# A change to a kernel

A Trainium2 kernel in raw Bass. Each change is traced through the code before it is run; then its result is given, and at the end why.

## The inputs

From the reference program:

~~~python
kernel_name = 'mk_gps_d1_gnn_r32_d4ed6f'
~~~

The reference program's inputs, by name, type and shape:

~~~text
x: float32 [3125, 256]
src: int32 [50000]
dst: int32 [50000]
L0_gnn_Wq: float32 [256, 256]
L0_gnn_bq: float32 [256]
L0_gnn_Wk: float32 [256, 256]
L0_gnn_bk: float32 [256]
L0_gnn_Wv: float32 [256, 256]
L0_gnn_bv: float32 [256]
L0_gnn_Wskip: float32 [256, 256]
L0_gnn_bskip: float32 [256]
L0_gnn_gamma: float32 [256]
L0_gnn_beta: float32 [256]
L0_mix_Wq: float32 [4, 256, 256]
L0_mix_Wk: float32 [4, 256, 256]
L0_mix_Wv: float32 [4, 256, 256]
L0_mix_Wo: float32 [4, 256, 256]
L0_mix_bo: float32 [4, 256]
L0_mix_ln1_g: float32 [4, 256]
L0_mix_ln1_b: float32 [4, 256]
L0_mix_W1: float32 [4, 256, 1024]
L0_mix_b1: float32 [4, 1024]
L0_mix_W2: float32 [4, 1024, 256]
L0_mix_b2: float32 [4, 256]
L0_mix_ln2_g: float32 [4, 256]
L0_mix_ln2_b: float32 [4, 256]
L0_ffn_attention_mask: float32 [8, 1, 1, 128]
L0_ffn_wr: float32 [256, 1]
L0_ffn_br: float32 [1]
L0_ffn_w1: float32 [256, 1024]
L0_ffn_b1: float32 [1024]
L0_ffn_w2: float32 [1024, 256]
L0_ffn_b2: float32 [256]
~~~

## The kernel

This version passes the check below. Parts that the changes do not touch are left out, as marked.

~~~python
import concourse.bass as bass
from concourse import mybir
from contextlib import ExitStack
F32 = mybir.dt.float32
I32 = mybir.dt.int32
ALU = mybir.AluOpType
ACT = mybir.ActivationFunctionType
AX = mybir.AxisListType
N, E, HID, HEADS, LAYERS, FF = 3125, 50000, 256, 8, 4, 1024
DH = HID // HEADS
P = 125
NT = N // P
G = 5
NG = NT // G
C = HID // 128
KC = FF // 128
EPP = E // P
T = 5
NB = EPP // T
VW = DH + 1
AW = HEADS * VW
TW = AW + HEADS
W7 = T + 2
KVW = HID + AW
NO_RUN = E
BIG = 1e30
EPS = 1e-5
GNN_SCALE = float(DH) ** -0.5
MIX_SCALE = float(DH) ** -0.25
CONSTS = 4 + 4
KEPT = max(1, int(0.5 * N)) - 1
RSQRT_SEED = float(0x5F3759DF)
class Order:
    def __init__(self, engine, sem):
        self.engine, self.sem, self.base, self.n = engine, sem, 0, 0
    def mark(self, instruction):
        self.n += 1
        instruction.then_inc(self.sem, 1)
        return self.n
    def need(self, n):
        self.engine.wait_ge(self.sem, self.base + n)
    def link(self, instruction):
        self.need(self.mark(instruction))
def gps_kernel(nc, A, out):
    ctx = ExitStack()
    with ctx:
        def sb(name, shape, dt=F32):
            return ctx.enter_context(nc.sbuf_tensor(name, shape, dt))
        def sem(name):
            return ctx.enter_context(nc.semaphore(name))
        def dram(name, shape):
            return nc.dram_tensor(name, shape, F32, kind="Internal").ap()
# ... lines 53 to 65 left out
        KV = sb("KV", [P, 2, T, KVW])
        QWB = sb("QWB", [P, N])
        ring = QWB[:, 0:G * HID].rearrange("p (j f) -> p j f", j=G)
        Q = QWB[:, 0:2 * T * HID].rearrange("p (k t f) -> p k t f", k=2, t=T)
        S = sb("S", [P, 2, T, TW])
# ... lines 71 to 99 left out
        w_qkv = sb("w_qkv", [128, C, 3 * HID])
        w_o = sb("w_o", [128, C, HID])
# ... lines 102 to 109 left out
        bo_b = sb("bo_b", [DH, HID])
# ... lines 111 to 121 left out
        mv = sb("mv", [P, NT, 2])
        mvs = sb("mvs", [P, G, 2])
        rstd = sb("rstd", [P, NT])
# ... lines 125 to 136 left out
        BD = sb("BD", [128, C, 128])
        BDT = sb("BDT", [128, C, 128])
# ... lines 139 to 159 left out
        bank = [ctx.enter_context(nc.psum_tensor(f"bank{i}", [128, 512], F32)) for i in range(8)]
        def psT(j):
            return bank[j % 2][:, 0:C * P].rearrange("p (c n) -> p c n", c=C)
        def psQ(j):
            return bank[2 + j % 2][0:P, 0:HID]
        def psKV(j):
            return bank[4 + j % 2][0:P, :]
        def psQK(j):
            return bank[2 + j % 2][0:P, :]
        def psVS(j):
            return bank[4 + j % 2][0:P, :]
        def psY(j):
            return bank[6 + j % 2][0:P, 0:HID]
        def psH(j, half):
            return bank[2 + 2 * (j % 2) + half][:, 0:4 * P].rearrange("p (k n) -> p k n", k=4)
        def psC(c):
            return bank[2 + c][:, 0:129]
        def psB(j):
            return bank[2 + j % 2][0:P, 0:AW]
        psX, psM = bank[7], bank[4]
        s_x, s_dst, s_idx, s_wg, s_const = [sem(f"x_loaded{g}") for g in range(NG)], sem("destinations_loaded"), sem("sources_loaded"), sem("gnn_weights_loaded"), sem("constants_loaded")
        s_wqkv, s_wo, s_w1, s_w2 = sem("wqkv_loaded"), sem("wo_loaded"), sem("w1_loaded"), sem("w2_loaded")
# ... lines 182 to 184 left out
        xh_ready, pt_done, hT_ready = sem("xh_ready"), sem("transposed_plus_5"), sem("hT_ready_plus_2")
        xh_copied = sem("xh_copied_plus_5")
        gp_done, gp_free, gp_stored = sem("gnn_products_done"), sem("gnn_products_read_plus_2"), sem("gnn_rows_stored_plus_1")
        skip_st = sem("skips_stored_plus_1")
        mix_start = sem("value_ones_set")
        d_f, d_st, d_b, d_row = sem("destinations_ready"), sem("destinations_stored"), sem("firsts_spread"), sem("node_partitions_ready")
        d_in, d_used, d_ok = [sem(f"destinations_gathered{j}") for j in range(G)], sem("destinations_used_plus_1"), sem("run_ends_ready")
# ... lines 192 to 200 left out
        ctx_done, bd_ok, bdt, bdt_ok, m_done, m_ok = (sem("context_done_plus_1"), sem("context_scaled"), sem("context_transposed"),
                                                      sem("contextT_read"), sem("M_done"), sem("M_read_plus_1"))
        at_done, at_free = sem("attention_done"), sem("attention_read_plus_2")
        q_ok = sem("query_sums_ready")
        ln1_ok, ln2_ok, b2_ok = sem("layer_norm_1_ready_by_group"), sem("layer_norm_2_ready"), sem("b2_added")
        h_done, hg_ok, y_done, y_free = sem("hidden_done"), sem("gelu_done_plus_1"), sem("ffn_done"), sem("ffn_read_plus_2")
        hd_in, hd_used = sem("first_runs_loaded"), sem("boundary_ready")
        b_t, b_k, b_m, b_f, b_d, b_e = sem("keys_transposed"), sem("keys_ready"), sem("maxima_found"), sem("maxima_transposed"), sem("factor_logits_ready"), sem("factors_ready")
# ... lines 209 to 211 left out
        f_pre, f_gelu, f_xmx = sem("gnn_out_ready_plus_1"), sem("gnn_gelu_done"), sem("residuals_added")
# ... lines 213 to 221 left out
        skip_v = skip_d.rearrange("(n p) f -> p n f", p=P)
        xn_v = xn_d.rearrange("(n p) f -> p n f", p=P)
        log_v = log[0:E, :].rearrange("(p t) f -> p t f", p=P)
        def row(v):
            return v.rearrange("(a n) -> a n", a=1)
        PER_LAYER = 3 * NT
        def w_a(L, i):
            return L * PER_LAYER + i + NT
        def w_c1(L, i):
            return L * PER_LAYER + i + 2 * NT
        def w_c2(L, i):
            return L * PER_LAYER + i + 3 * NT
        def w_f(i):
            return i + NT + LAYERS * PER_LAYER
        def settle(engine):
            engine.sem_inc(waited, 1)
        def groups(engine, body):
            with engine.Fori(0, NG - 1) as g:
                body(g, False)
            body(NG - 1, True)
        block = ctx.enter_context(nc.Block())
        @block.sync
        def _(sp):
# ... lines 245 to 249 left out
            for i, b in enumerate(("L0_gnn_bq", "L0_gnn_bk", "L0_gnn_bv", "L0_gnn_bskip")):
                sp.dma_start(gnn_b[:, i * HID:(i + 1) * HID], row(A[b]).to_broadcast([P, HID])).then_inc(s_wg, 16)
            sp.dma_start(src_i[:, :], A["src"].rearrange("(p t) -> p t", p=P)).then_inc(s_idx, 16)
            sp.wait_ge(d_f, 1)
# ... lines 254 to 258 left out
            sp.dma_start(b1_ffn[:, :], A["L0_ffn_b1"].rearrange("(c k) -> k c", k=128), allow_slow_non_contiguous=True).then_inc(s_const, 16)
            sp.dma_start(b2_row[:, :], row(A["L0_ffn_b2"])).then_inc(s_const, 16)
            sp.dma_start(br_b[:, :], row(A["L0_ffn_br"]).to_broadcast([P, 1])).then_inc(s_const, 16)
            with sp.Fori(0, NG) as g:
                sp.wait_ge(gp_free, g * G + G + 2)
                settle(sp)
                sp.wait_ge(xh_copied, g * G + G + G)
                settle(sp)
                sp.dma_start(skip_v[:, bass.ds(g * G, G), :], ring[:, :, :]).then_inc(skip_st, 16)
                sp.dma_start(q_v[:, bass.ds(g * G, G), :], qe[:, bass.ds(g * G, G), :]).then_inc(gp_stored, 16)
                sp.dma_start(kv_v[:, bass.ds(g * G, G), 0:HID], kst[:, bass.ds(g * G, G), :]).then_inc(gp_stored, 16)
                sp.dma_start(kv_v[:, bass.ds(g * G, G), HID:KVW], vst[:, bass.ds(g * G, G), :]).then_inc(gp_stored, 16)
                sp.dma_start(xn_v[:, bass.ds(g * G, G), :], xm[:, bass.ds(g * G, G), :]).then_inc(gp_stored, 16)
            with sp.Fori(0, LAYERS) as L:
                sp.wait_ge(ctx_done, L + 1)
                for i, w in enumerate(("L0_mix_Wq", "L0_mix_Wk", "L0_mix_Wv")):
                    sp.dma_start(w_qkv[:, :, i * HID:(i + 1) * HID], A[w][bass.ds(L, 1), :, :].rearrange("l (c k) n -> k (l c) n", k=128)).then_inc(s_wqkv, 16)
                sp.wait_ge(m_ok, L + 1)
                sp.dma_start(w_o[:, :, :], A["L0_mix_Wo"][bass.ds(L, 1), :, :].rearrange("l (c k) n -> k (l c) n", k=128)).then_inc(s_wo, 16)
                sp.dma_start(bo_b[:, :], A["L0_mix_bo"][bass.ds(L, 1), :].to_broadcast([DH, HID])).then_inc(s_wo, 16)
                sp.wait_ge(gp_done, NT)
                sp.wait_ge(y_free, L * NT + 2)
                sp.dma_start(w_big[:, :, :], A["L0_mix_W1"][bass.ds(L, 1), :, :].rearrange("l (c k) n -> k (l c) n", k=128)).then_inc(s_w1, 16)
                sp.dma_start(w_down[:, :, :], A["L0_mix_W2"][bass.ds(L, 1), :, :].rearrange("l (c k) n -> k (l c) n", k=128)).then_inc(s_w2, 16)
                sp.dma_start(b2_b[:, :], A["L0_mix_b2"][bass.ds(L, 1), :].to_broadcast([P, HID])).then_inc(s_w2, 16)
            sp.wait_ge(ctx_done, LAYERS + 1)
            for i, v in enumerate(("L0_gnn_gamma", "L0_gnn_beta")):
                sp.dma_start(vecs[:, i, :], row(A[v]).to_broadcast([P, HID])).then_inc(s_vec, 16)
            sp.dma_start(vecs[:, 2, :], A["L0_ffn_wr"].rearrange("n a -> a n").to_broadcast([P, HID])).then_inc(s_vec, 16)
            sp.wait_ge(skip_st, 16 * NG + 1)
            sp.dma_start(kst[:, :, :], xn_v).then_inc(xn_in, 16)
            sp.dma_start(vst[:, :, 0:HID], skip_v).then_inc(skip_in, 16)
            sp.wait_ge(at_free, LAYERS * NT + 2)
            sp.dma_start(qe[:, :, :], x_v).then_inc(x_in, 16)
            sp.wait_ge(y_free, LAYERS * NT + 2)
            sp.dma_start(w_big[:, :, :], A["L0_ffn_w1"].rearrange("(c k) n -> k c n", k=128)).then_inc(s_w1, 16)
            sp.dma_start(w_down[:, :, :], A["L0_ffn_w2"].rearrange("(c k) n -> k c n", k=128)).then_inc(s_w2, 16)
            sp.wait_ge(w_ok, 1)
            sp.dma_start(w_d, wcol[:, :]).then_inc(w_st, 16)
            sp.wait_ge(w_st, 16)
            sp.dma_start(QWB[:, :], w_d.rearrange("p n -> (p n)").rearrange("(a f) -> a f", a=1).to_broadcast([P, N])).then_inc(w_b, 16)
            with sp.Fori(0, NG) as g:
                sp.wait_ge(o_ok, g + 1)
# ... lines 302 to 304 left out
        def _(gp):
# ... lines 306 to 317 left out
            def gather(b, k, between=None):
                gp.wait_ge(e_logits_used, b + 1)
                order.mark(gp.tensor_copy(idx[:, k, 0, :], src_i[:, bass.ds(b * T, T)]))
                order.link(gp.tensor_copy(idx[:, k, 1, :], dst_i[:, bass.ds(b * T, T)]))
                settle(gp)
                for t in range(T):
                    gp.indirect_dma_start(out=Q[:, k, t, :], out_offset=None, in_=q_tab,
                                          in_offset=bass.IndirectOffsetOnAxis(ap=idx[:, k, 1, t:t + 1], axis=0)).then_inc(e_gath[k], 16)
                if between:
                    between()
                gp.wait_ge(e_used, b + 1)
                settle(gp)
                for t in range(T):
                    gp.indirect_dma_start(out=KV[:, k, t, :], out_offset=None, in_=kv_tab,
                                          in_offset=bass.IndirectOffsetOnAxis(ap=idx[:, k, 0, t:t + 1], axis=0)).then_inc(e_gath[k], 16)
            def store(b, k):
                gp.wait_ge(e_state, b + 1)
                settle(gp)
                gp.dma_start(log_v[:, bass.ds(b * T, T), :], S[:, k, :, :]).then_inc(e_scat[k], 16)
            gp.wait_ge(d_st, 16)
            gp.wait_ge(d_row, 1)
            with gp.Fori(0, NG) as g:
                gp.wait_ge(d_used, g + 1)
                settle(gp)
                order.base, order.n = g, 0
# ... lines 343 to 350 left out
            gp.wait_ge(e_prep, 1)
            gp.wait_ge(gp_stored, 4 * 16 * NG + 1)
            gp.memset(vmix[:, :, :, 128:129], 1.0).then_inc(mix_start, 1)
            gp.wait_ge(d_ok, 1)
            gp.wait_ge(s_idx, 16)
            gather(0, 0)
            gather(1, 1)
            PER = 2 * 2
            start = order.n
            def turn(r, more=True, between=None):
                order.base, order.n = start + r * PER, 0
                for k in range(2):
                    if more:
                        gather(2 * r + 2 + k, k, between if k == 0 else None)
                    store(2 * r + k, k)
            def bias(L, g):
                gp.wait_ge(xh_ready, w_c2(L, g * G + G - 1) + 1)
                settle(gp)
                for j in range(G):
                    ins = gp.tensor_tensor(xm[:, g * G + j, :], xm[:, g * G + j, :], b2_b[:, :], ALU.add)
                ins.then_inc(b2_ok, 1)
            def layer(L, more):
                with gp.Fori(0, NG) as g:
                    turn(L * (2 * NG) + g)
                gp.wait_ge(q_ok, L + 1)
                settle(gp)
                gp.wait_ge(ctx_done, L + 2)
                settle(gp)
                with gp.Fori(0, NG) as g:
                    for j in range(G):
# ... lines 381 to 383 left out
                        gp.tensor_tensor(xh[:, j, :].rearrange("p (h d) -> p h d", d=DH), qe[:, i, :].rearrange("p (h d) -> p h d", d=DH),
                                         qsum[:, bass.ds(i * HEADS, HEADS)].unsqueeze(2).to_broadcast([P, HEADS, DH]), ALU.mult).then_inc(xh_ready, 1)
                gp.wait_ge(s_w2, L * 32 + 32)
                settle(gp)
# ... lines 388 to 395 left out
            order.base, order.n = 0, start + (NB // 2 - 1) * PER
            gp.wait_ge(ctx_done, LAYERS + 1)
            gp.iota(iota_row[:, :], pattern=[[1, P]], base=0, channel_multiplier=0, allow_small_or_imprecise_dtypes=True).then_inc(gn, 1)
            gp.affine_select(out=lower[:, :], in_=ones[0:P, 0:P], compare_op=ALU.is_gt, fill=0.0, base=0,
                             pattern=[[-1, P]], channel_multiplier=1).then_inc(gn, 1)
            for k in range(2):
                gp.wait_ge(e_scat[k], 16 + 16 * (NB // 2))
            gp.wait_ge(e_state, NB)
            gp.indirect_dma_start(out=hd[:, :], out_offset=None, in_=log,
                                  in_offset=bass.IndirectOffsetOnAxis(ap=end_i[:, NT:NT + 1], axis=0)).then_inc(hd_in, 16)
            base = order.n
# ... lines 407 to 417 left out
            gp.wait_ge(s_vec, 3 * 16)
            gp.wait_ge(y_free, LAYERS * NT + 2)
            with gp.Fori(0, NG) as g:
                order.base, order.n = base + NG + g, 0
                rows = qe[:, bass.ds(g * G, G), :]
                order.link(gp.tensor_tensor(rows, rows, xm[:, bass.ds(g * G, G), :], ALU.add))
                settle(gp)
                gp.tensor_tensor(rows, rows, vecs[:, 1:2, :].to_broadcast([P, G, HID]), ALU.add).then_inc(f_xmx, 1)
        @block.vector
        def _(v):
# ... lines 428 to 430 left out
            def enter(register, per):
                order.base, order.n = total[0] + register * per, 0
            def leave(turns, per):
                assert order.n == per, (order.n, per)
                total[0] += turns * per
                order.base, order.n = 0, total[0]
            def straight():
                total[0] = order.n
            def inv_std(n0, n):
                a, y, t = nr_v[:, 0:n], nr_i[:, 0:n].bitcast(F32), nr_t[:, 0:n]
                link(nc.vector.tensor_scalar(a, mv[:, bass.ds(n0, n), 1], EPS, None, ALU.add))
                link(nc.vector.tensor_scalar(nr_i[:, 0:n], nr_v[:, 0:n].bitcast(I32), -0.5, RSQRT_SEED, ALU.mult, ALU.add))
                for step in range(3):
                    link(nc.vector.tensor_tensor(t, y, y, ALU.mult))
                    link(nc.vector.tensor_tensor(t, t, a, ALU.mult))
                    link(nc.vector.tensor_scalar(t, t, -0.5, 1.5, ALU.mult, ALU.add))
                    link(nc.vector.tensor_tensor(rstd[:, bass.ds(n0, n)] if step == 2 else y, y, t, ALU.mult))
                link(nc.vector.scalar_tensor_tensor(out=nmr[:, bass.ds(n0, n)], in0=mv[:, bass.ds(n0, n), 0], scalar=-1.0,
                                                    in1=rstd[:, bass.ds(n0, n)], op0=ALU.mult, op1=ALU.mult))
            INV = 15
            v.sem_inc(pt_done, G)
            v.sem_inc(xh_copied, G)
            for s in (gp_stored, skip_st, hg_ok, ctx_done, m_ok, f_pre, d_used):
                v.sem_inc(s, 1)
            v.sem_inc(hT_ready, 2)
            v.sem_inc(gp_free, 2)
# ... lines 457 to 478 left out
            def aggregate(g):
                settle(v)
                for j in range(G):
                    n = mark(nc.vector.bn_aggr(mvs[:, j, :], bst[:, j, :]))
                need(n)
                settle(v)
                link(nc.vector.tensor_copy(mv[:, bass.ds(g * G, G), :], mvs[:, :, :]))
            def stats(g):
                for j in range(G):
                    n = mark(nc.vector.bn_stats(bst[:, j, :], xm[:, g * G + j, :]))
                need(n)
                aggregate(g)
# ... lines 491 to 496 left out
            def rows_of_x(i, j):
                v.wait_ge(pt_done, i + 1)
                v.wait_ge(xh_copied, i + 1)
                nc.vector.tensor_scalar(xh[:, j, :], xm[:, i, :], mv[:, i, 0:1], rstd[:, bass.ds(i, 1)],
                                        ALU.subtract, ALU.mult).then_inc(xh_ready, 1)
            for j in range(G):
                rows_of_x(j, j)
# ... lines 504 to 524 left out
            def gnn_group(g, last):
                enter(g, 2 * G)
                for j in range(G):
# ... lines 528 to 530 left out
                    nc.vector.tensor_tensor(kst[:, i, :], psQK(j)[:, HID:2 * HID], gnn_b[:, HID:2 * HID], ALU.add)
                    nc.vector.tensor_tensor(vgnn[:, i, :, 0:DH], psVS(j)[:, 0:HID].rearrange("p (h d) -> p h d", d=DH),
                                            gnn_b[:, 2 * HID:3 * HID].rearrange("p (h d) -> p h d", d=DH), ALU.add)
                    if j == 0:
                        v.wait_ge(skip_st, g * 16 + 1)
                    nc.vector.tensor_tensor(ring[:, j, :], psVS(j)[:, HID:2 * HID], gnn_b[:, 3 * HID:4 * HID], ALU.add).then_inc(gp_free, 1)
                    if not last:
                        rows_of_x(i + G, j)
# ... lines 539 to 544 left out
                v.sem_inc(d_used, 1)
            groups(v, gnn_group)
            leave(NG, 2 * G)
            link(nc.vector.tensor_scalar(part_f[:, :], part_f[:, :], float(EPP), -1.0 - NO_RUN, ALU.mult, ALU.add))
            link(nc.vector.tensor_tensor(end_f[:, 0:NT], part_f[:, :], upto[:, :], ALU.add))
            for t, op in ((own, ALU.is_gt), (firsts, ALU.is_lt)):
                link(nc.vector.scalar_tensor_tensor(out=end_f[:, 0:NT], in0=t[:, :], scalar=0.5, in1=end_f[:, 0:NT], op0=op, op1=ALU.mult))
            link(nc.vector.tensor_scalar(end_f[:, :], end_f[:, :], float(NO_RUN), None, ALU.add))
            link(nc.vector.tensor_copy(end_i[:, :], end_f[:, :]))
            v.sem_inc(d_ok, 1)
            v.wait_ge(xh_ready, NT)
            mark(nc.vector.memset(mv[:, :, 0], 0.0))
            link(nc.vector.tensor_tensor(mv[:, :, 1], mv[:, :, 1], rstd[:, :], ALU.mult))
            link(nc.vector.tensor_tensor(mv[:, :, 1], mv[:, :, 1], rstd[:, :], ALU.mult))
            straight()
            inv_std(0, NT)
            v.sem_inc(ln1_ok, NG)
            straight()
            def seven(t):
                return t.rearrange("p (h w) -> p h w", h=HEADS)
# ... lines 565 to 598 left out
            EDGE = 10 + T
            def edge_steps(turn):
                b = 2 * turn
                edge_logits(b, turn, 0)
                yield
                edge_sums(b, turn, 0)
                edge_logits(b + 1, turn, 1)
                yield
                edge_sums(b + 1, turn, 1)
                yield
            def residual(L, g, done, free, prepare=None):
                for j in range(G + 1):
                    i = g * G + j
                    if j < G:
                        v.wait_ge(done, L * NT + i + 1)
                        nc.vector.tensor_tensor(xm[:, i, :], psY(j), xm[:, i, :], ALU.add).then_inc(free, 1)
                        if prepare:
                            prepare(j)
                    if j:
                        v.wait_ge(free, L * NT + i - 1 + 3)
                        settle(v)
                        n = mark(nc.vector.bn_stats(bst[:, j - 1, :], xm[:, i - 1, :]))
                need(n)
                aggregate(g)
            def layer_a(L, g):
                edges = edge_steps(L * (2 * NG) + g)
                for j in range(G):
                    i = g * G + j
                    if j in (0, 2, 4):
                        next(edges)
                    ps = psQ(j).rearrange("p (h d) -> p h d", d=DH)
                    v.wait_ge(qk_done, L * NT + i + 1)
                    link(nc.vector.tensor_reduce(out=mx8[:, j, :], in_=ps, axis=AX.X, op=ALU.max))
                    nc.vector.tensor_tensor(qe[:, i, :].rearrange("p (h d) -> p h d", d=DH), ps,
                                            mx8[:, j, :].unsqueeze(2).to_broadcast([P, HEADS, DH]), ALU.subtract).then_inc(qsub, 1)
                    v.wait_ge(qk_act, L * NT + i + 3)
                    n = mark(nc.vector.tensor_tensor(kmx[:, :], kmx[:, :], kst[:, i, :], ALU.max))
                need(n)
            LA = 2 * G + 2 * EDGE
            assert NB == LAYERS * 2 * NG * 2
            with v.Fori(0, LAYERS) as L:
                LAYER = 1 + NG * LA + 4 + (NG + 1) + 12 + NG * (1 + 2 * G) + INV + NG * (1 + 2 * G + INV + 2 * EDGE)
                lbase = total[0] + L * LAYER
                used = [0]
                def part(register, per):
                    order.base, order.n = lbase + used[0] + register * per, 0
                def end_part(turns, per):
                    assert order.n == per, (order.n, per)
                    used[0] += turns * per
# ... lines 648 to 650 left out
                settle(v)
                v.wait_ge(gp_stored, 4 * 16 * NG + 1)
                with v.Fori(0, NG) as g:
                    part(g, LA)
# ... lines 655 to 684 left out
                part(0, 12)
                v.wait_ge(ctx_done, L + 2)
                for c in range(C):
                    n = mark(nc.vector.reciprocal(rS[:, c:c + 1], psC(c)[:, 128:129]))
# ... lines 689 to 699 left out
                link(nc.vector.tensor_tensor(m_sb[0:DH, 0, :], m_sb[0:DH, 0, :], bo_b[:, :], ALU.add))
                end_part(1, 12)
                v.sem_inc(m_ok, 1)
                PER = 1 + 2 * G
                with v.Fori(0, NG) as g:
                    part(g, PER)
                    residual(L, g, at_done, at_free)
                end_part(NG, PER)
                part(0, INV)
                inv_std(0, NT)
                v.sem_inc(ln2_ok, 1)
                end_part(1, INV)
                PER = 1 + 2 * G + INV + 2 * EDGE
                with v.Fori(0, NG) as g:
                    part(g, PER)
                    turn = L * (2 * NG) + NG + g
                    v.wait_ge(b2_ok, L * NG + g + 1)
                    settle(v)
                    def logits(j):
                        if j in (1, 3):
                            edge_logits(2 * turn + j // 2, turn, j // 2)
# ... lines 721 to 729 left out
            def node_onehots(g, j):
                for s in range(2):
                    n = mark(nc.vector.tensor_scalar(onehots[:, j, s, :], iota_row[:, :], key_tile[:, s, bass.ds(g * G + j, 1)], None, ALU.is_equal))
                need(n)
                v.sem_inc(oh_ok, 1)
# ... lines 735 to 775 left out
            rows_of = lambda t, g: t[:, bass.ds(g * G, G), 0:HID]
            def sums_group(g, last):
                for j in range(G):
                    v.wait_ge(f_run[j], g * 16 + 16)
# ... lines 780 to 786 left out
                link(nc.vector.reciprocal(s40[:, :], s40[:, :]))
                v.wait_ge(f_pre, g + 1)
                settle(v)
                link(nc.vector.tensor_tensor(mean.rearrange("p (x d) -> p x d", d=DH), heads(agg)[:, :, 0:DH],
                                             s40[:, :].unsqueeze(2).to_broadcast([P, G * HEADS, DH]), ALU.mult))
                nc.vector.tensor_tensor(rows_of(vst, g), rows_of(vst, g), mean.rearrange("p (j f) -> p j f", j=G), ALU.add).then_inc(f_pre, 1)
            def group_stats(g):
                settle(v)
                for j in range(G):
                    n = mark(nc.vector.bn_stats(bst[:, j, :], vst[:, g * G + j, 0:HID]))
                need(n)
                aggregate(g)
            def plus_x_group(g):
                v.wait_ge(f_gelu, g + 1)
                settle(v)
                link(nc.vector.tensor_tensor(rows_of(vst, g), rows_of(vst, g), rows_of(kst, g), ALU.add))
                group_stats(g)
            SUMS, PLUS = 2 * G + 3, 2 + 2 * G
# ... lines 805 to 822 left out
            def x1_group(g):
                v.wait_ge(y_normed, g * G + G)
                settle(v)
                link(nc.vector.tensor_tensor(rows_of(vst, g), rows_of(vst, g), vecs[:, 0:1, :].to_broadcast([P, G, HID]), ALU.mult))
                v.wait_ge(f_xmx, g + 1)
                settle(v)
                link(nc.vector.tensor_tensor(rows_of(vst, g), rows_of(vst, g), rows_of(qe, g), ALU.add))
                group_stats(g)
                inv_std(g * G, G)
                v.sem_inc(x1_norm, 1)
            def weights_group(g):
                for j in range(G):
                    i = g * G + j
                    n = mark(nc.vector.tensor_scalar(kst[:, i, :], vst[:, i, 0:HID], rstd[:, bass.ds(i, 1)], nmr[:, bass.ds(i, 1)],
                                                     ALU.mult, ALU.add))
                need(n)
                for j in range(G):
                    i = g * G + j
                    mark(nc.vector.scalar_tensor_tensor(out=dots[:, j, :], in0=kst[:, i, :], scalar=1.0, in1=vecs[:, 2, :],
                                                        op0=ALU.mult, op1=ALU.mult, accum_out=wcol[:, bass.ds(i, 1)]))
                link(nc.vector.tensor_tensor(rows_of(qe, g), rows_of(vst, g), rows_of(kst, g), ALU.add))
                v.sem_inc(xx_ok, 1)
# ... lines 845 to 880 left out
        def _(act):
            order = Order(act, act_order)
            def turned(w, j, gain, shift):
                act.wait_ge(pt_done, w + 1 + G)
                if gain is None:
                    nc.scalar.activation(hT[:, j % 3, :, :], psT(j), ACT.Copy).then_inc(hT_ready, 1)
                else:
                    nc.scalar.activation(hT[:, j % 3, 0, :], psT(j)[:, 0, :], ACT.Identity, scale=gain[0], bias=shift[0])
                    nc.scalar.activation(hT[:, j % 3, 1, :], psT(j)[:, 1, :], ACT.Identity, scale=gain[1], bias=shift[1]).then_inc(hT_ready, 1)
            def normalised(w, i, j):
                act.wait_ge(pt_done, w + 1)
                settle(act)
                nc.scalar.activation(xh[:, j, :], xm[:, i, :], ACT.Identity, scale=rstd[:, bass.ds(i, 1)],
                                     bias=nmr[:, bass.ds(i, 1)]).then_inc(xh_ready, 1)
            def hidden(h0, i, j, function, bias):
                for half in range(2):
                    act.wait_ge(h_done, h0 + i * 2 + half + 1)
                    for k in range(4):
                        ins = nc.scalar.activation(hg[:, j % 2, 4 * half + k, :], psH(j, half)[:, k, :], function,
                                                   bias=bias[:, 4 * half + k:4 * half + k + 1])
                    ins.then_inc(hg_ok, 1)
            with act.Fori(0, NG) as g:
                for j in range(G):
                    i = g * G + j
                    act.wait_ge(xh_ready, i + 1)
                    nc.scalar.activation(xm[:, i, :], xh[:, j, :], ACT.Copy).then_inc(xh_copied, 1)
                    turned(i, j, None, None)
            def edge_weights(turn, k):
                act.wait_ge(e_logit, 2 * turn + k + 1)
                nc.scalar.activation(E7[:, k, :], E7[:, k, :], ACT.Exp, scale=GNN_SCALE).then_inc(e_exp, 1)
            act.wait_ge(s_const, 16 * CONSTS)
            with act.Fori(0, LAYERS) as L:
                act.wait_ge(hg_ok, L * (2 * NT) + 1)
                settle(act)
                order.base, order.n = L * 3, 0
# ... lines 916 to 919 left out
                gain1, shift1, gain2, shift2 = ([cur[:, s, c:c + 1] for c in range(C)] for s in range(4))
                act.wait_ge(ln1_ok, L * NG + 1)
                settle(act)
                for j in range(G):
# ... lines 924 to 926 left out
                def projections(g, last):
                    if not last:
                        act.wait_ge(ln1_ok, L * NG + g + 2)
                        settle(act)
                    for j in range(G):
# ... lines 932 to 938 left out
                            normalised(w_a(L, i + G), i + G, j)
                        act.wait_ge(qsub, L * NT + i + 3)
                        nc.scalar.activation(qe[:, i, :], qe[:, i, :], ACT.Exp, scale=MIX_SCALE).then_inc(qexp, 1)
                        if j in (0, 2):
                            edge_weights(L * (2 * NG) + g, j // 2)
                groups(act, projections)
                with act.Fori(0, NG) as g:
# ... lines 946 to 948 left out
                with act.Fori(0, NG) as g:
                    for j in range(G):
                        turned(w_c1(L, g * G + j), j, None, None)
                act.wait_ge(ln2_ok, L + 1)
                settle(act)
                for j in range(G):
                    normalised(w_c2(L, j), j, j)
                turned(w_c2(L, 0), 0, gain2, shift2)
                def ffn(g, last):
                    for j in range(G):
                        i = g * G + j
                        if j + 1 < G or not last:
                            turned(w_c2(L, i + 1), (j + 1) % G, gain2, shift2)
                        hidden(L * (2 * NT), i, j, ACT.Gelu, cur_b1)
                        if not last:
                            normalised(w_c2(L, i + G), i + G, j)
                    for k in range(2):
                        edge_weights(L * (2 * NG) + NG + g, k)
# ... lines 967 to 969 left out
            with act.Fori(0, NG) as g:
                act.wait_ge(f_pre, g + 2)
                settle(act)
                nc.scalar.activation(vst[:, bass.ds(g * G, G), 0:HID], vst[:, bass.ds(g * G, G), 0:HID], ACT.Gelu).then_inc(f_gelu, 1)
# ... lines 974 to 977 left out
            def normalised_x1(g, i, j):
                act.wait_ge(x1_norm, g + 1)
                act.wait_ge(pt_done, w_f(i) + 1)
                settle(act)
                nc.scalar.activation(xh[:, j, :], vst[:, i, 0:HID], ACT.Identity, scale=rstd[:, bass.ds(i, 1)],
                                     bias=nmr[:, bass.ds(i, 1)]).then_inc(xh_ready, 1)
            for j in range(G):
                normalised_x1(0, j, j)
            turned(w_f(0), 0, None, None)
            def ffn_rows(g, j):
                i = g * G + j
                act.wait_ge(xx_ok, g + 1)
                act.wait_ge(y_done, i + 1 + LAYERS * NT)
                settle(act)
                nc.scalar.activation(vst[:, i, 0:HID], psY(j), ACT.Copy).then_inc(f_y, 1)
            def routed_ffn(g, last):
                for j in range(G):
                    i = g * G + j
                    if j + 1 < G or not last:
                        turned(w_f(i + 1), (j + 1) % G, None, None)
                    hidden(LAYERS * 2 * NT, i, j, ACT.Gelu_apprx_tanh, b1_ffn)
                    if not last:
                        normalised_x1(g + 1, i + G, j)
                    if j:
                        ffn_rows(g, j - 1)
                ffn_rows(g, G - 1)
            groups(act, routed_ffn)
        @block.tensor
        def _(pe):
            mm = nc.tensor.matmul
            def room(sem, n, j):
                pe.wait_ge(sem, n + 1 + (j == 0))
            def turn(w, j):
                pe.wait_ge(xh_ready, w + 1)
                room(hT_ready, w, j)
                for c in range(C):
                    ins = nc.tensor.transpose(psT(j)[:, c, :], xh[:, j, c * 128:(c + 1) * 128], ident[0:P, 0:P])
                ins.then_inc(pt_done, 1)
            def ffn_up(i, j):
                for half in range(2):
                    for k in range(4):
                        for c in range(C):
                            ins = mm(psH(j, half)[:, k, :], w_big[:, c, (4 * half + k) * 128:(4 * half + k + 1) * 128], hT[:, j % 3, c, :],
                                     start=(c == 0), stop=(c == C - 1))
                    ins.then_inc(h_done, 1)
            def ffn_down(free, y0, h0, i, j, bias):
                room(free, y0 + i, j)
                if bias:
                    mm(psY(j), ones[0:1, 0:P], b2_row[0:1, :], start=True, stop=False)
                for half in range(2):
                    pe.wait_ge(hg_ok, h0 + i * 2 + half + 2)
                    for k in range(4 * half, 4 * half + 4):
                        ins = mm(psY(j), hg[:, j % 2, k, :], w_down[:, k, :], start=(k == 0 and not bias), stop=(k == KC - 1))
                ins.then_inc(y_done, 1)
            def ffn(w, free, y0, h0, bias):
                turn(w(0), 0)
                def up(i, j):
                    pe.wait_ge(hT_ready, w(i) + 3)
                    ffn_up(i, j)
                def group(g, last):
                    turn(w(g * G + 1), 1)
                    up(g * G, 0)
                    for j in range(G):
                        i = g * G + j
                        if j + 2 < G or (j + 2 == G and not last):
                            turn(w(i + 2), (j + 2) % G)
                        if j + 1 < G:
                            up(i + 1, j + 1)
                        ffn_down(free, y0, h0, i, j, bias)
                groups(pe, group)
            pe.wait_ge(gn, 8)
            pe.wait_ge(d_f, 1)
            mm(psX[0:P, 0:P], ends[:, 0:1].to_broadcast([P, P]), ident[0:P, 0:P], start=True, stop=True).then_inc(d_b, 1)
            pe.wait_ge(s_wg, 8 * 16)
            turn(0, 0)
            def gnn_group(g, last):
                for j in range(G):
                    i = g * G + j
                    if j + 1 < G or not last:
                        turn(i + 1, (j + 1) % G)
                    pe.wait_ge(hT_ready, i + 3)
                    room(gp_free, i, j)
                    for half, ps in enumerate((psQK(j), psVS(j))):
                        for c in range(C):
                            ins = mm(ps, hT[:, j % 3, c, :], w_big[:, c, half * 512:(half + 1) * 512], start=(c == 0), stop=(c == C - 1))
                    ins.then_inc(gp_done, 1)
            groups(pe, gnn_group)
            with pe.Fori(0, LAYERS) as L:
                pe.wait_ge(s_wqkv, L * 48 + 48)
                settle(pe)
                turn(w_a(L, 0), 0)
                def projections(g, last):
                    for j in range(G):
                        i = g * G + j
# ... lines 1072 to 1097 left out
                for c in range(C):
                    ins = mm(psC(c), zeros[:, 0:128], zeros[:, :], start=False, stop=True)
                ins.then_inc(ctx_done, 1)
                pe.wait_ge(bd_ok, L + 1)
                for c in range(C):
                    ins = nc.tensor.transpose(psX[:, c * 128:(c + 1) * 128], BD[:, c, :], ident[:, :])
                ins.then_inc(bdt, 1)
                pe.wait_ge(bdt_ok, L + 1)
                pe.wait_ge(s_wo, L * 32 + 32)
                for c in range(C):
                    ins = mm(psM[:, c * HID:(c + 1) * HID], BDT[:, c, :], w_o[:, c, :], start=True, stop=True)
                ins.then_inc(m_done, 1)
                pe.wait_ge(m_ok, L + 2)
                settle(pe)
                turn(w_c1(L, 0), 0)
                def attention(g, last):
                    for j in range(G):
                        i = g * G + j
                        if j + 1 < G or not last:
                            turn(w_c1(L, i + 1), (j + 1) % G)
                        pe.wait_ge(hT_ready, w_c1(L, i) + 3)
                        room(at_free, L * NT + i, j)
                        for c in range(C):
                            ins = mm(psY(j), hT[:, j % 3, c, :], m_sb[:, c, :], start=(c == 0), stop=(c == C - 1))
                        ins.then_inc(at_done, 1)
                groups(pe, attention)
                pe.wait_ge(s_w1, L * 16 + 16)
                pe.wait_ge(s_w2, L * 32 + 32)
                settle(pe)
                ffn(lambda i: w_c2(L, i), y_free, L * NT, L * (2 * NT), False)
            pe.wait_ge(b_k, 1)
            for i in range(4):
                ins = nc.tensor.transpose(psX[0:HEADS, i * 128:i * 128 + P], keys[:, i, :], ident[0:P, 0:P])
# ... lines 1131 to 1143 left out
            pe.wait_ge(s_const, 16 * CONSTS)
            pe.wait_ge(s_w1, LAYERS * 16 + 16)
            pe.wait_ge(s_w2, LAYERS * 32 + 16)
            ffn(w_f, f_y, 0, LAYERS * 2 * NT, True)
INS = ["x", "src", "dst", "L0_gnn_Wq", "L0_gnn_bq", "L0_gnn_Wk", "L0_gnn_bk", "L0_gnn_Wv", "L0_gnn_bv", "L0_gnn_Wskip", "L0_gnn_bskip",
# ... lines 1149 to 1151 left out
def kernel(**inputs):
# ... lines 1153 to 1157 left out
    for name in INS:
        a = np.ascontiguousarray(inputs[name])
        arrays["in_" + name] = a
        aps[name] = nc.dram_tensor("in_" + name, a.shape, mybir.dt.from_np(a.dtype), kind="ExternalInput").ap()
    out = nc.dram_tensor("out", [N, HID], F32, kind="ExternalOutput").ap()
# ... lines 1163 to 1166 left out
~~~

## The check

Each version is built for the chip and then run in the instruction-level simulator with its race detector on. The run must end, and the outputs must be finite and agree with the reference within bounds. A version can fail by a data race, a semaphore race, a deadlock, NaN or inf, wrong values, a read of memory that it has not written, or a refusal by the build. The simulator fills memory that was never written with NaN and refuses most reads of bytes that still belong to an earlier tile.

## Change 1, to the kernel above

~~~diff
--- before.py
+++ after.py
@@ -185,7 +185,7 @@
         xh_ready, pt_done, hT_ready = sem("xh_ready"), sem("transposed_plus_5"), sem("hT_ready_plus_2")
         xh_copied = sem("xh_copied_plus_5")
         gp_done, gp_free, gp_stored = sem("gnn_products_done"), sem("gnn_products_read_plus_2"), sem("gnn_rows_stored_plus_1")
-        skip_st = sem("skips_stored_plus_1")
+        skip_st = [sem(f"skips_stored{i}_plus_1") for i in range(2)]
         mix_start = sem("value_ones_set")
         d_f, d_st, d_b, d_row = sem("destinations_ready"), sem("destinations_stored"), sem("firsts_spread"), sem("node_partitions_ready")
         d_in, d_used, d_ok = [sem(f"destinations_gathered{j}") for j in range(G)], sem("destinations_used_plus_1"), sem("run_ends_ready")
@@ -202,7 +202,7 @@
                                                       sem("contextT_read"), sem("M_done"), sem("M_read_plus_1"))
         at_done, at_free = sem("attention_done"), sem("attention_read_plus_2")
         q_ok = sem("query_sums_ready")
-        ln1_ok, ln2_ok, b2_ok = sem("layer_norm_1_ready_by_group"), sem("layer_norm_2_ready"), sem("b2_added")
+        ln1_ok, ln2_ok, b2_ok = sem("layer_norm_1_ready_by_group"), sem("layer_norm_2_ready_by_group"), sem("b2_added")
         h_done, hg_ok, y_done, y_free = sem("hidden_done"), sem("gelu_done_plus_1"), sem("ffn_done"), sem("ffn_read_plus_2")
         hd_in, hd_used = sem("first_runs_loaded"), sem("boundary_ready")
         b_t, b_k, b_m, b_f, b_d, b_e = sem("keys_transposed"), sem("keys_ready"), sem("maxima_found"), sem("maxima_transposed"), sem("factor_logits_ready"), sem("factors_ready")
@@ -259,33 +259,46 @@
             sp.dma_start(b1_ffn[:, :], A["L0_ffn_b1"].rearrange("(c k) -> k c", k=128), allow_slow_non_contiguous=True).then_inc(s_const, 16)
             sp.dma_start(b2_row[:, :], row(A["L0_ffn_b2"])).then_inc(s_const, 16)
             sp.dma_start(br_b[:, :], row(A["L0_ffn_br"]).to_broadcast([P, 1])).then_inc(s_const, 16)
+            def projection_weights(L):
+                for i, w in enumerate(("L0_mix_Wq", "L0_mix_Wk", "L0_mix_Wv")):
+                    sp.dma_start(w_qkv[:, :, i * HID:(i + 1) * HID], A[w][bass.ds(L, 1), :, :].rearrange("l (c k) n -> k (l c) n", k=128)).then_inc(s_wqkv, 16)
+            def output_weights(L):
+                sp.dma_start(w_o[:, :, :], A["L0_mix_Wo"][bass.ds(L, 1), :, :].rearrange("l (c k) n -> k (l c) n", k=128)).then_inc(s_wo, 16)
+                sp.dma_start(bo_b[:, :], A["L0_mix_bo"][bass.ds(L, 1), :].to_broadcast([DH, HID])).then_inc(s_wo, 16)
+            projection_weights(0)
+            output_weights(0)
             with sp.Fori(0, NG) as g:
+                sp.wait_ge(gp_free, g * G + 2 + 2)
+                settle(sp)
+                sp.dma_start(skip_v[:, bass.ds(g * G, 2), :], ring[:, 0:2, :]).then_inc(skip_st[0], 16)
                 sp.wait_ge(gp_free, g * G + G + 2)
                 settle(sp)
                 sp.wait_ge(xh_copied, g * G + G + G)
                 settle(sp)
-                sp.dma_start(skip_v[:, bass.ds(g * G, G), :], ring[:, :, :]).then_inc(skip_st, 16)
+                sp.dma_start(skip_v[:, bass.ds(g * G + 2, G - 2), :], ring[:, 2:G, :]).then_inc(skip_st[1], 16)
                 sp.dma_start(q_v[:, bass.ds(g * G, G), :], qe[:, bass.ds(g * G, G), :]).then_inc(gp_stored, 16)
                 sp.dma_start(kv_v[:, bass.ds(g * G, G), 0:HID], kst[:, bass.ds(g * G, G), :]).then_inc(gp_stored, 16)
                 sp.dma_start(kv_v[:, bass.ds(g * G, G), HID:KVW], vst[:, bass.ds(g * G, G), :]).then_inc(gp_stored, 16)
                 sp.dma_start(xn_v[:, bass.ds(g * G, G), :], xm[:, bass.ds(g * G, G), :]).then_inc(gp_stored, 16)
-            with sp.Fori(0, LAYERS) as L:
-                sp.wait_ge(ctx_done, L + 1)
-                for i, w in enumerate(("L0_mix_Wq", "L0_mix_Wk", "L0_mix_Wv")):
-                    sp.dma_start(w_qkv[:, :, i * HID:(i + 1) * HID], A[w][bass.ds(L, 1), :, :].rearrange("l (c k) n -> k (l c) n", k=128)).then_inc(s_wqkv, 16)
-                sp.wait_ge(m_ok, L + 1)
-                sp.dma_start(w_o[:, :, :], A["L0_mix_Wo"][bass.ds(L, 1), :, :].rearrange("l (c k) n -> k (l c) n", k=128)).then_inc(s_wo, 16)
-                sp.dma_start(bo_b[:, :], A["L0_mix_bo"][bass.ds(L, 1), :].to_broadcast([DH, HID])).then_inc(s_wo, 16)
+            def ffn_weights(L):
                 sp.wait_ge(gp_done, NT)
                 sp.wait_ge(y_free, L * NT + 2)
                 sp.dma_start(w_big[:, :, :], A["L0_mix_W1"][bass.ds(L, 1), :, :].rearrange("l (c k) n -> k (l c) n", k=128)).then_inc(s_w1, 16)
                 sp.dma_start(w_down[:, :, :], A["L0_mix_W2"][bass.ds(L, 1), :, :].rearrange("l (c k) n -> k (l c) n", k=128)).then_inc(s_w2, 16)
                 sp.dma_start(b2_b[:, :], A["L0_mix_b2"][bass.ds(L, 1), :].to_broadcast([P, HID])).then_inc(s_w2, 16)
+            with sp.Fori(0, LAYERS - 1) as L:
+                ffn_weights(L)
+                sp.wait_ge(ctx_done, L + 2)
+                projection_weights(L + 1)
+                sp.wait_ge(m_ok, L + 2)
+                output_weights(L + 1)
+            ffn_weights(LAYERS - 1)
             sp.wait_ge(ctx_done, LAYERS + 1)
             for i, v in enumerate(("L0_gnn_gamma", "L0_gnn_beta")):
                 sp.dma_start(vecs[:, i, :], row(A[v]).to_broadcast([P, HID])).then_inc(s_vec, 16)
             sp.dma_start(vecs[:, 2, :], A["L0_ffn_wr"].rearrange("n a -> a n").to_broadcast([P, HID])).then_inc(s_vec, 16)
-            sp.wait_ge(skip_st, 16 * NG + 1)
+            for i in range(2):
+                sp.wait_ge(skip_st[i], 16 * NG + 1)
             sp.dma_start(kst[:, :, :], xn_v).then_inc(xn_in, 16)
             sp.dma_start(vst[:, :, 0:HID], skip_v).then_inc(skip_in, 16)
             sp.wait_ge(at_free, LAYERS * NT + 2)
@@ -351,7 +364,7 @@
             gp.wait_ge(e_prep, 1)
             gp.wait_ge(gp_stored, 4 * 16 * NG + 1)
             gp.memset(vmix[:, :, :, 128:129], 1.0).then_inc(mix_start, 1)
-            gp.wait_ge(d_ok, 1)
+            gp.wait_ge(d_used, NG + 1)
             gp.wait_ge(s_idx, 16)
             gather(0, 0)
             gather(1, 1)
@@ -400,6 +413,7 @@
                              pattern=[[-1, P]], channel_multiplier=1).then_inc(gn, 1)
             for k in range(2):
                 gp.wait_ge(e_scat[k], 16 + 16 * (NB // 2))
+            gp.wait_ge(d_ok, 1)
             gp.wait_ge(e_state, NB)
             gp.indirect_dma_start(out=hd[:, :], out_offset=None, in_=log,
                                   in_offset=bass.IndirectOffsetOnAxis(ap=end_i[:, NT:NT + 1], axis=0)).then_inc(hd_in, 16)
@@ -450,7 +464,7 @@
             INV = 15
             v.sem_inc(pt_done, G)
             v.sem_inc(xh_copied, G)
-            for s in (gp_stored, skip_st, hg_ok, ctx_done, m_ok, f_pre, d_used):
+            for s in (gp_stored, *skip_st, hg_ok, ctx_done, m_ok, f_pre, d_used):
                 v.sem_inc(s, 1)
             v.sem_inc(hT_ready, 2)
             v.sem_inc(gp_free, 2)
@@ -531,8 +545,8 @@
                     nc.vector.tensor_tensor(kst[:, i, :], psQK(j)[:, HID:2 * HID], gnn_b[:, HID:2 * HID], ALU.add)
                     nc.vector.tensor_tensor(vgnn[:, i, :, 0:DH], psVS(j)[:, 0:HID].rearrange("p (h d) -> p h d", d=DH),
                                             gnn_b[:, 2 * HID:3 * HID].rearrange("p (h d) -> p h d", d=DH), ALU.add)
-                    if j == 0:
-                        v.wait_ge(skip_st, g * 16 + 1)
+                    if j in (0, 2):
+                        v.wait_ge(skip_st[j // 2], g * 16 + 1)
                     nc.vector.tensor_tensor(ring[:, j, :], psVS(j)[:, HID:2 * HID], gnn_b[:, 3 * HID:4 * HID], ALU.add).then_inc(gp_free, 1)
                     if not last:
                         rows_of_x(i + G, j)
@@ -545,6 +559,13 @@
                 v.sem_inc(d_used, 1)
             groups(v, gnn_group)
             leave(NG, 2 * G)
+            v.wait_ge(xh_ready, NT)
+            mark(nc.vector.memset(mv[:, :, 0], 0.0))
+            link(nc.vector.tensor_tensor(mv[:, :, 1], mv[:, :, 1], rstd[:, :], ALU.mult))
+            link(nc.vector.tensor_tensor(mv[:, :, 1], mv[:, :, 1], rstd[:, :], ALU.mult))
+            straight()
+            inv_std(0, NT)
+            v.sem_inc(ln1_ok, NG)
             link(nc.vector.tensor_scalar(part_f[:, :], part_f[:, :], float(EPP), -1.0 - NO_RUN, ALU.mult, ALU.add))
             link(nc.vector.tensor_tensor(end_f[:, 0:NT], part_f[:, :], upto[:, :], ALU.add))
             for t, op in ((own, ALU.is_gt), (firsts, ALU.is_lt)):
@@ -552,13 +573,6 @@
             link(nc.vector.tensor_scalar(end_f[:, :], end_f[:, :], float(NO_RUN), None, ALU.add))
             link(nc.vector.tensor_copy(end_i[:, :], end_f[:, :]))
             v.sem_inc(d_ok, 1)
-            v.wait_ge(xh_ready, NT)
-            mark(nc.vector.memset(mv[:, :, 0], 0.0))
-            link(nc.vector.tensor_tensor(mv[:, :, 1], mv[:, :, 1], rstd[:, :], ALU.mult))
-            link(nc.vector.tensor_tensor(mv[:, :, 1], mv[:, :, 1], rstd[:, :], ALU.mult))
-            straight()
-            inv_std(0, NT)
-            v.sem_inc(ln1_ok, NG)
             straight()
             def seven(t):
                 return t.rearrange("p (h w) -> p h w", h=HEADS)
@@ -624,7 +638,7 @@
                 edges = edge_steps(L * (2 * NG) + g)
                 for j in range(G):
                     i = g * G + j
-                    if j in (0, 2, 4):
+                    if j in (1, 3):
                         next(edges)
                     ps = psQ(j).rearrange("p (h d) -> p h d", d=DH)
                     v.wait_ge(qk_done, L * NT + i + 1)
@@ -634,10 +648,11 @@
                     v.wait_ge(qk_act, L * NT + i + 3)
                     n = mark(nc.vector.tensor_tensor(kmx[:, :], kmx[:, :], kst[:, i, :], ALU.max))
                 need(n)
+                next(edges)
             LA = 2 * G + 2 * EDGE
             assert NB == LAYERS * 2 * NG * 2
             with v.Fori(0, LAYERS) as L:
-                LAYER = 1 + NG * LA + 4 + (NG + 1) + 12 + NG * (1 + 2 * G) + INV + NG * (1 + 2 * G + INV + 2 * EDGE)
+                LAYER = 1 + NG * LA + 4 + (NG + 1) + 12 + NG * (1 + 2 * G + INV) + NG * (1 + 2 * G + INV + 2 * EDGE)
                 lbase = total[0] + L * LAYER
                 used = [0]
                 def part(register, per):
@@ -700,15 +715,13 @@
                 link(nc.vector.tensor_tensor(m_sb[0:DH, 0, :], m_sb[0:DH, 0, :], bo_b[:, :], ALU.add))
                 end_part(1, 12)
                 v.sem_inc(m_ok, 1)
-                PER = 1 + 2 * G
+                PER = 1 + 2 * G + INV
                 with v.Fori(0, NG) as g:
                     part(g, PER)
                     residual(L, g, at_done, at_free)
+                    inv_std(g * G, G)
+                    v.sem_inc(ln2_ok, 1)
                 end_part(NG, PER)
-                part(0, INV)
-                inv_std(0, NT)
-                v.sem_inc(ln2_ok, 1)
-                end_part(1, INV)
                 PER = 1 + 2 * G + INV + 2 * EDGE
                 with v.Fori(0, NG) as g:
                     part(g, PER)
@@ -939,7 +952,7 @@
                             normalised(w_a(L, i + G), i + G, j)
                         act.wait_ge(qsub, L * NT + i + 3)
                         nc.scalar.activation(qe[:, i, :], qe[:, i, :], ACT.Exp, scale=MIX_SCALE).then_inc(qexp, 1)
-                        if j in (0, 2):
+                        if j in (1, 3):
                             edge_weights(L * (2 * NG) + g, j // 2)
                 groups(act, projections)
                 with act.Fori(0, NG) as g:
@@ -949,12 +962,15 @@
                 with act.Fori(0, NG) as g:
                     for j in range(G):
                         turned(w_c1(L, g * G + j), j, None, None)
-                act.wait_ge(ln2_ok, L + 1)
+                act.wait_ge(ln2_ok, L * NG + 1)
                 settle(act)
                 for j in range(G):
                     normalised(w_c2(L, j), j, j)
                 turned(w_c2(L, 0), 0, gain2, shift2)
                 def ffn(g, last):
+                    if not last:
+                        act.wait_ge(ln2_ok, L * NG + g + 2)
+                        settle(act)
                     for j in range(G):
                         i = g * G + j
                         if j + 1 < G or not last:
~~~

### Trace

1. Hunks in order.
   - `skip_st` becomes two semaphores.
   - `ln2_ok` is renamed and counts groups.
   - SP: layer 0's `w_qkv`, `w_o`, `bo_b` loads go ahead of the GNN loop. The skip store is split into ring slots 0:2 and 2:5. The layer loop is rotated, and the final skip wait covers both semaphores.
   - Pool: `d_ok` before the gathers becomes `d_used, NG + 1`, and `d_ok` is awaited before the `hd` gather.
   - Vector: initial increments for both skips, waits at j = 0 and 2, and the layer-norm-1 block placed before the `end_i` block. Edge steps move to j = 1, 3 and the loop's end. `inv_std` runs per group, with `LAYER` and `PER` adjusted.
   - ACT: edge weights at j = 1, 3; `ln2_ok` waits per group.

2. Skip split. `gp_free` starts at 2 and gains 1 per row. For g = 0 the first store waits for 4, so slots 0 and 1 are written; the second waits for 7, so all five are. At g = 1, Vector rewrites slot 0 after `skip_st[0]` ≥ 17 and slot 2 after `skip_st[1]` ≥ 17. Each semaphore starts at 1 and takes 16 per group. The last trip needs 4*16+1 = 65 and SP's final wait 81 = 16*5+1. Every slot has its own guard.

3. Does the `Q` gather, which aliases `ring`, outrun the last skip read? Pool waits `gp_stored` ≥ 321, whose increments come from later DMAs with the same 125-partition shape on the same SP queue. By the Trainium skill's DMA page, the engine count comes from the slowest dimension (125 gives 5), and the semaphore write lands after earlier writes of that SDMA engine. Both halves are issued ahead of those four stores with that same dimension, so the final increments cover them.

4. Rotated SP loop. Before, trip L = 0 waited for `ctx_done` ≥ 1 and `m_ok` ≥ 1, both met by Vector's initial increments. The new sequence is projection 0, output 0, then ffn 0, projection 1, output 1, up to ffn 3. `projection_weights(L + 1)` waits for `ctx_done` ≥ L+2 and `output_weights(L + 1)` for `m_ok` ≥ L+2, the old thresholds. PE's `s_wqkv` target L*48+48 and `s_wo` target L*32+32 keep their counts. `w_big` still waits for `gp_done` ≥ 25. The printed GNN matmuls read `w_big`, not `w_qkv` or `w_o`, so the early loads touch buffers not yet in use there.

5. `d_ok`. `d_used` is 1 plus five increments, so `NG + 1` = 6 is reachable after the last group. `end_i` is read by the `hd` gather, now behind `gp.wait_ge(d_ok, 1)`. Whether the run-end scratch aliases a gather buffer lies in left-out allocations; no printed line shows it.

6. Moved layer-norm block. `xh_ready` ≥ 25 means every `rows_of_x` has finished, so `memset(mv[:, :, 0])` follows its readers. The links between the two multiplications and `inv_std` order the uses of `rstd`. `straight()` only records `order.n`, so the final total is unchanged. ACT starting layer 0 earlier does not touch `end_f`.

7. Edge steps: a deadlock? Three `next` calls remain: j = 1, j = 3 and after `need(n)`. Vector emits logits(b) before row 1's `qsub`; ACT runs weights k = 0 after row 1's exponential, and Vector's sums(b) come at j = 3. Then logits(b+1) precede row 3's `qsub`, ACT runs k = 1 after it, and the closing sums follow. The marks still total LA. `edge_logits` and `edge_sums` bodies are left out, but the printed order has no cycle.

8. `ln2_ok` counts. `residual` marks 5 + 5 + 1 = 11, `inv_std` 15, so PER = 26 agrees with `1 + 2 * G + INV`. ACT waits L*5+1 for group 0, then L*5+g+2 before group g+1; the largest is L*5+5. `mv`, `rstd` and `nmr` slices are per group, so ACT's reads and Vector's writes are disjoint. Pool's `bias` on group g waits for that group's `xh_ready`, after its residual.

9. What else hung on the old wait? `act.wait_ge(ln2_ok, L + 1)` came after all 25 attention rows had been read from PSUM. `psY(j)` is bank 6 for even j and 7 for odd j, shared by attention and `ffn_down`. Row 24 (j = 4) uses bank 6; ffn row 0 (j = 0) also uses bank 6.

10. Does PE wait for row 24's read some other way? In attention, `room(at_free, L * NT + 24, 4)` asks for L*25+25. With `at_free` starting at 2 (the "plus_2" name; `residual` waits `i - 1 + 3` for row i-1), this proves reads through row 22 only. Rows 23 and 24 may be unread when PE leaves attention. `s_w1` and `s_w2` lead to SP's `y_free` ≥ L*25+2, which concerns the previous layer.

11. Follow PE to the first `ffn_down`. `turn(w_c2(L, 0), 0)` needs `xh_ready`, from ACT after `ln2_ok` ≥ L*5+1: group 0. `ffn_up` needs `hT_ready`, again ACT. `ffn_down` calls `room(y_free, L*25, 0)`, asking L*25+2, satisfied at the start of the layer's ffn and silent on `at_free`. Then `pe.wait_ge(hg_ok, ...)` comes from ACT's `hidden`, which in ffn(0) follows `ln2_ok` ≥ L*5+2: group 1. ACT's `pt_done` waits come back to PE itself.

12. So the chain into `mm(psY(0), ...)` at row 0 reaches Vector no later than row 22's read (via `at_free`) and group 1's `ln2_ok`. Vector's `tensor_tensor(xm[:, 24, :], psY(4), ...)` sits in group 4 after that. PE writing bank 6 and Vector reading bank 6 in the same partitions are unordered. Could ffn row 1 on bank 7 against row 23 be similar? Yes: `y_free` for row 1 is also L*25+2.

13. In ordinary timing Vector has only two adds left while PE runs many matmuls and ACT a GELU, so values would likely be right; but no wait proves it. The skill's PSUM page calls for semaphore guarding by bank and quadrant, since hardware does not arbitrate. The race detector judges exactly this missing order.

14. Weighing: counts, deadlocks and the other moved reads close on printed lines. One fault stands, present from layer 0: the per-group `ln2_ok` drops the only order between attention's last PSUM reads and the ffn's first PSUM write. The forecast is a data race on bank 6, between PE's `ffn_down` and Vector's `residual`.

Verdict before the run: it fails with a data race (chance of passing: 8 in 100).

### Result

The version failed with a data race.

~~~text
PsumBankConflict: PSUM bank conflict (core 0): PE WRITE(bank6) and the earlier DVE READ(bank6) both use PSUM bank 6, partitions 0-31, and nothing orders them: the earlier instruction is DVE instruction #709 and engine PE is only synchronized with DVE instructions through #705.
Prior Instruction I-2634 : DVE TensorTensor out=[dt.float32@xm_set:R[DVE_tmp_2639][[6400, 125], [1, 256]]] in=[dt.float32@bank6_set:[[512, 125], [1, 256]], dt.float32@xm_set:R[DVE_tmp_2639][[6400, 125], [1, 256]]] op=AluOpType.add  update:S[attention_read_plus_2]++1
Current Instruction I-6385 :  PE Matmult wait:S[gelu_done_plus_1]>=R[PE_tmp_6382] out=[dt.float32@bank6_set:[[512, 125], [1, 256]]] in=[dt.float32@w_down_set:[[2048, 128], [1, 256]], dt.float32@hg_set:[[2000, 128], [1, 125]]] start_tensor_calc=True stop_tensor_calc=False tile_size=(128, 128) tile_position=(0, 0) 
~~~

## Trying a fix

Steps 10 to 12 found it: counting adds and `bn_stats`, #705 is row 22's add and #709 row 24's, whose bank 6 read I-6385 overwrites. `ffn_down` must await all attention reads; waiting there leaves `turn` and `ffn_up` early. Bank 7 is covered by program order.

~~~diff
--- before.py
+++ after.py
@@ -1038,4 +1038,6 @@
                     ins.then_inc(h_done, 1)
             def ffn_down(free, y0, h0, i, j, bias):
+                if j == 0:
+                    pe.wait_ge(at_free, y0 + NT + 2)
                 room(free, y0 + i, j)
                 if bias:
~~~

`at_free` starts at 2 and gains 25 per layer, so L*NT+NT+2 counts every attention read. Vector's residual loop needs only `at_done`, already signalled, so the wait closes no cycle. In the routed ffn `y0` is 0 and 27 was passed long before. Per-group `ln2_ok` stays. The remaining risk is a second fault in later layers or left-out lines; the printed counts show none. Chance of passing: 87 in 100.

The patched version passed the check.

The pass confirms that the added `at_free` wait closes the conflict and that the check finds no second fault behind it; the patched version was not run on a chip. It cures the fault and keeps per-group `ln2_ok`. `ffn_down` for row 0, and the work that PE issues after it, can no longer overlap attention's last reads; in later groups the wait is already met. The pass does not test the row numbers read into #705 and #709, which assume that `settle` is not counted.

## Why change 1 failed

The deciding rule, from the Trainium skill's PSUM page, is that two engines' accesses to one bank and quadrant must be ordered, since the hardware does not arbitrate. On a chip an overlap could raise a collision error and give wrong read data (not run).

Before the change, `act.wait_ge(ln2_ok, L + 1)` followed all 25 reads, and PE inherited that order through `xh_ready`.

The trace in hindsight. Steps 9 to 12 decided it, and they hold. The last sentence of step 2 is too strong: two waits guard the five slots, the one at j = 0 for slots 0 and 1 and the one at j = 2 for slots 2 to 4, and Vector's program order carries them to the later slots. The result bears out the bank 6 pair. The bank 7 pair, rows 23 and 1, which step 12 named, is not in the message; by the printed counts it exists, and the patched version closes it, because row 1 follows row 0 on PE. The pass also clears, for the checker, the moved `d_ok` and the edge steps, where steps 5 and 7 rested on left-out lines. The starting value 2 of `at_free` in step 10 was taken from its name; its increment is not printed, but the wait `i - 1 + 3` agrees.

To carry over. When a wait on a whole phase becomes a wait per group, list every buffer and PSUM bank whose use on another engine relied on the old wait, directly or through a third engine. Check that each order is still given by some chain of waits: a writer after the last reader and after the previous writer, a reader after its writer, and in one PSUM bank and quadrant any two engines' accesses.
